# A change to a kernel

A Trainium2 kernel in raw Bass. Each change is traced through the code before it is run; then its result is given, and at the end why.

## The inputs

The reference program's inputs, by name, type and shape:

~~~text
L0_attn_x: float16 [4, 512, 512]
L0_attn_Wq: float16 [512, 512]
L0_attn_Wk: float16 [512, 128]
L0_attn_Wv: float16 [512, 128]
L0_attn_Wo: float16 [512, 512]
L0_ffn_SU_ug: float32 [512]
L0_ffn_SU_dp: float32 [2048]
L0_ffn_Wscale_ug: float32 [4096]
L0_ffn_Wscale_dp: float32 [512]
L0_ffn_W_up: float32 [2048, 512]
L0_ffn_W_gate: float32 [2048, 512]
L0_ffn_W_down: float32 [512, 2048]
L1_attn_Wq: float32 [384, 512]
L1_attn_Wk: float32 [384, 512]
L1_attn_Wv: float32 [384, 512]
L1_attn_Wo: float32 [512, 384]
L1_attn_Wb: float32 [6, 512]
L1_attn_Wa: float32 [6, 512]
L1_attn_Wg: float32 [384, 512]
L1_attn_conv_q: float32 [384, 4]
L1_attn_conv_k: float32 [384, 4]
L1_attn_conv_v: float32 [384, 4]
L1_attn_o_norm_w: float32 [64]
L1_attn_A_log: float32 [6]
L1_attn_dt_bias: float32 [6]
L1_ffn_up_weight: float32 [2048, 512]
L1_ffn_down_weight: float32 [512, 2048]
L1_ffn_up_scale: float32 [2048]
L1_ffn_down_scale: float32 [512]
L1_ffn_output_scale: float32 [1]
~~~

## The kernel

This version passes the check below. Parts that the changes do not touch are left out, as marked.

~~~python
import concourse.bass as bass
from concourse import mybir
from contextlib import ExitStack
F32 = mybir.dt.float32
F16 = mybir.dt.float16
I32 = mybir.dt.int32
ALU = mybir.AluOpType
ACT = mybir.ActivationFunctionType
AX = mybir.AxisListType
P = 128
B, T, D = 4, 512, 512
KT = D // P
TT = T // P
NT = B * TT
NH, NKV = 32, 8
G = NH // NKV
DH = D // NH
VW = 2 * DH
SC = G * TT
INTER = 2048
FT = INTER // P
UG = 2 * FT
NCH = UG // 4
SUM_RAISE = 2048.0
NU = B * NKV
STEPS = SC // 2
BSTEPS = NKV * STEPS
LAG = 9
SLOTS = 4
OT = KT + 1
FFN_STEP = 32
DOWN_END = (8, 16, 24, 32)
OUT_STEP = (17, 19, 28, 35)
Q_STEP, V_STEP, K_STEP = 5, 43, 49
TEND = B * BSTEPS + OUT_STEP[-1] + 4
CHUNKS = (0, 4, 1, 5, 2, 6, 3, 7)
PREP = 1
# ... lines 38 to 47 stand in the diff
DN_ORDER = (0, 2, 3, 4, 5, 6, 7, 1)
def gb_order():
    order = [("xnT", n) for n in range(KT)]
    for t in range(TEND):
        b, m = t // BSTEPS, t % BSTEPS
        if t % 4 == (PREP + 1) % 4 and 0 <= (t - PREP) // 4 < NCH:
            order.append(("sum", (t - PREP) // 4))
        if t in TURN_STEP:
            order.append(("xnT", KT + TURN_STEP.index(t)))
        if 0 <= t - PREP - 2 < NCH * KT:
# ... lines 58 to 78 left out
def misc_order():
    order = [("k", 0), ("q", 0), ("v", 0)]
    for t in range(TEND):
        b, m = t // BSTEPS, t % BSTEPS
        if t % STEPS == 0 and 0 < t <= NU * STEPS:
            order.append(("mT", t // STEPS - 1))
        if t in DN_AT:
            order.append(("dn", DN_AT.index(t)))
        if t % 16 == Q_STEP and t // 16 + 1 < NU // 2:
# ... lines 88 to 95 left out
def shared_buffers(nc, ctx):
    both = ctx.enter_context(nc.sbuf_tensor("both", [P, 2 * KT * 2 * INTER], F16))
    rows = ctx.enter_context(nc.sbuf_tensor("rows", [P, KT * B * T], F16))
    W = {"ug_hi": both[:, 0:KT * 2 * INTER].rearrange("p (k n) -> p k n", k=KT),
# ... lines 100 to 102 left out
    n3 = n2 + HT * D
    W["w1"] = both[:, 0:n1].rearrange("p (i k n) -> p i k n", i=2, k=KT)
    W["up"] = both[:, n1:n2].rearrange("p (k n) -> p k n", k=KT)
    W["down"] = both[:, n2:n3].rearrange("p (k n) -> p k n", k=HT)
    W["wst"] = both[:, n1:2 * n1].bitcast(F32).rearrange("p (k n) -> p k n", k=KT)
    W["xT"] = rows[:, 0:KT * 2 * T].rearrange("p (k i t) -> p k i t", k=KT, i=2)
    W["xb"] = rows[:, KT * 2 * T:].bitcast(F32)
    left, at = both[:, n3:].bitcast(F32), 0
    for name, n in (("cmat", 4 * P), ("dsc", D), ("onw", KW), ("blocks", HD), ("ident16", P // 2), ("cw", NM * CONV),
                    ("usn", HT), ("ab", 2 * LH), ("negA", LH), ("hsel", 2), ("rowm", 1), ("osc", 1), ("am", 3), ("ama", 2),
                    ("pw", 2), ("ipw", 2), ("un", 1), ("unh", 1), ("onec", 1), ("expo", 48), ("st", 6 * TT), ("mv", 2 * TT),
                    ("rs0", TT), ("rs", TT)):
        W[name] = left[:, at:at + n]
        at += n
    W["cmat"] = W["cmat"].rearrange("p (i c) -> p i c", i=4)
    W["cw"] = W["cw"].rearrange("p (m c) -> p m c", m=NM)
    W["ident16"] = W["ident16"].bitcast(F16)
# ... lines 120 to 122 left out
def layer0(nc, d, x1_dram, W):
    ctx = ExitStack()
    with ctx:
        def sb(name, shape, dt):
            return ctx.enter_context(nc.sbuf_tensor(name, shape, dt))
# ... lines 128 to 131 left out
        ident = sb("ident", [P, P], F16)
# ... lines 133 to 137 left out
        wq = sb("wq", [P, KT, NH * DH], F16)
        wk = sb("wk", [P, KT, NKV * DH], F16)
        wv = sb("wv", [P, KT, NKV * DH], F16)
        wo = sb("wo", [P, KT, D], F16)
        ug_hi, ug_lo, xnT = W["ug_hi"], W["ug_lo"], W["xnT"]
        dn = sb("dn", [P, FT, D], F32)
# ... lines 144 to 147 left out
        wsd = sb("wsd", [P, D], F32)
        amax = sb("amax", [P, 2 + 2 * NCH], F32)
        amaxa = sb("amaxa", [P, 1 + NCH], F32)
        powr = sb("powr", [P, 1 + NCH], F32)
        invp = sb("invp", [P, 1 + NCH], F32)
# ... lines 153 to 163 left out
        st = sb("st", [P, NT, 6], F32)
        mv = sb("mv", [P, NT, 2], F32)
        sd = sb("sd", [P, NT], F32)
        rs = sb("rs", [P, NT], F32)
        h = sb("h", [P, FT, T], F32)
        hflat = h[:, :, :].rearrange("p a b -> p (a b)")
        bfly = [hflat[:, i * 2048:(i + 1) * 2048].rearrange("p (k n) -> p k n", k=KT) for i in range(2)]
# ... lines 171 to 182 stand in the diff
        oT = sb("oT", [P, OT, T], F16)
        tg = sb("tg", [P, T], F32)
        fd = sb("fd", [P, 2, D], F32)
        th = sb("th", [P, 2, D], F32)
        xres = sb("xres", [P, 2, D], F16)
# ... lines 188 to 194 stand in the diff
        mags = (th[:, 1, :], fd[:, 1, :])
        def h16(ft, part):
            return h[:, ft, :].bitcast(F16)[:, part * T:(part + 1) * T]
        def dn16(ft, part):
            return dn[:, DN_HOME[ft], :].bitcast(F16)[:, part * D:(part + 1) * D]
        def x16(b):
            return ug_lo[:, :, CHUNKS[2 * b] * 512:(CHUNKS[2 * b] + 1) * 512]
# ... lines 202 to 204 left out
            return dn[:, i, :] if i < FT else fd[:, 0, :]
        S = {n: sem(n) for n in (
            "x_in0", "x_in1", "x_in2", "x_in3", "const_in", "w_in0", "w_in1", "dn_in0", "dn_in1", "proj_in", "wo_in", "had_in", "scal_in",
            "stats", "mvr", "sd_ready", "rs_ready", "xn_ready",
            "amax_ready", "amax_all", "pow_a", "pow_b", "suc_ready", "bf1", "ug_hi_ready", "sc_ready", "dbf", "dn_abs", "dn_sum", "wmax", "wmax_all", "top_in", "top_a", "dn_hi", "row_full", "row_hi", "row_lo",
            "init", "slots_set", "heads_in0", "heads_in1", "heads_in2", "heads_in3",
            "sa_ps", "max_done", "sb_ps", "p_ready", "pv_done", "o_free", "rl_ready", "o_done", "oT_ready",
# ... lines 212 to 219 stand in the diff
        @block.sync
        def _(sp):
            def load_x(b):
                sp.dma_start(x16(b), d["x"][b].rearrange("(t p) n -> p t n", p=P)).then_inc(S[f"x_in{b}"], 16)
            def load_chunk(p):
                if p >= 2:
                    sp.wait_ge(S["bf1"], (p - 1) * 2)
                    sp.wait_ge(S["amax_ready"], p)
                sp.dma_start(wbuf[p % 2], d["ug"][CHUNKS[p]]).then_inc(S[f"w_in{p % 2}"], 16)
            load_x(0)
            sp.dma_start(ident[:, :], d["ident16"]).then_inc(S["const_in"], 16)
            sp.dma_start(onecol[:, :], d["onecol"]).then_inc(S["const_in"], 16)
# ... lines 232 to 243 left out
            def load_heads(u):
                b, g, slot = u // NKV, u % NKV, u % SLOTS
# ... lines 246 to 248 left out
                    sp.wait_ge(S["slots_set"], 2)
                else:
                    sp.wait_ge(S["sb_ps"], (u - SLOTS + 1) * SC)
                for j in range(G):
                    r = 64 * (u % 2) + DH * j
                    sp.dma_start(qs[32 * j:32 * j + DH, slot, :], qst[r:r + DH, u // 2 % 2, :]).then_inc(S[f"heads_in{slot}"], 16)
                    sp.dma_start(ks[32 * j:32 * j + DH, slot, :], kst[DH * g:DH * g + DH, :]).then_inc(S[f"heads_in{slot}"], 16)
# ... lines 256 to 277 stand in the diff
                sp.dma_start(raw[i % 3], src).then_inc(S[f"t_raw{i % 3}"], 16)
            load_heads(0)
            load_heads(1)
            load_chunk(1)
            for t in range(TEND):
                b, m = t // BSTEPS - 1, t % BSTEPS
                if t in (5, 8):
# ... lines 285 to 288 left out
                if t - B * BSTEPS in RAW_AT:
                    load_raw(RAW_AT.index(t - B * BSTEPS))
                if t == 29:
                    sp.dma_start(wo[:, :, :], d["wo"]).then_inc(S["wo_in"], 16)
                if (t - PREP - 2) % 4 == 0 and 2 <= (t - PREP - 2) // 4 + 2 < NCH:
                    load_chunk((t - PREP - 2) // 4 + 2)
                if t % STEPS == STEPS - 2 and 1 < t // STEPS + 2 < NU:
                    load_heads(t // STEPS + 2)
# ... lines 297 to 310 left out
        def _(pool):
# ... lines 312 to 315 left out
            pool.memset(vaug[:, :, :, :, :], 1.0).then_inc(S["init"], 1)
            def all_reduce(c):
                pool.wait_ge(S["amax_ready"], c + 1)
                pool.partition_all_reduce(amaxa[:, c:c + 1], amax[:, c:c + 1], P,
                                          bass.bass_isa.ReduceOp.max).then_inc(S["amax_all"], 1)
# ... lines 321 to 331 left out
                    pool.tensor_tensor(row32, row32, mags[ft % 2], ALU.add).then_inc(S["dn_sum"], 1)
            def low_rows(b, ft):
                k = b * FT + ft
                pool.wait_ge(S["row_hi"], k + 1)
                pool.wait_ge(S["row_lo"], k)
                pool.tensor_tensor(h16(ft, 1), row32, h16(ft, 0), ALU.subtract).then_inc(S["row_lo"], 1)
            def residual(n):
# ... lines 339 to 344 stand in the diff
            down_sums()
            pool.wait_ge(S["dn_sum"], FT - 1)
            pool.wait_ge(S["bf1"], 2 * DN_BEGIN)
            for k in range(len(DN_STEPS)):
                dn_pair(k)
            for t in range(FFN_STEP + 2, TEND):
                b, m = t // BSTEPS, t % BSTEPS
                if b == B and m == 3:
                    pool.wait_ge(S["gb_full"], GO["gu", B - 1, UG - 1] + 1)
# ... lines 354 to 368 stand in the diff
        def _(v):
            def statistics(b):
                v.wait_ge(S[f"x_in{b}"], 16)
                for tt in range(TT):
                    v.bn_stats(st[:, b * TT + tt, :], x16(b)[:, tt, :]).then_inc(S["stats"], 1)
                for tt in range(b * TT, (b + 1) * TT):
                    v.wait_ge(S["stats"], tt + 1)
# ... lines 376 to 410 left out
            def chunk_max(p):
                v.wait_ge(S[f"w_in{p % 2}"], 16 * (p // 2 + 1))
# ... lines 413 to 421 left out
            def bound_inputs():
                v.wait_ge(S["amax_ready"], NCH + 1)
                v.tensor_tensor(amax[:, 1 + NCH:1 + 2 * NCH], amax[:, 1:1 + NCH], amax[:, 1:1 + NCH], ALU.mult).then_inc(S["top_in"], 1)
                v.wait_ge(S["dn_sum"], FT - 1)
                v.tensor_reduce(amax[:, 1 + 2 * NCH:2 + 2 * NCH], row32, AX.X, ALU.max,
# ... lines 427 to 431 left out
            def read_bounds(bank):
                v.tensor_reduce(top[:, 0:2], bank[:, 1:1 + NCH].rearrange("p (a s) -> p s a", s=2), AX.X, ALU.max).then_inc(S["top_a"], 1)
                v.tensor_scalar(top[:, 3:4], bank[:, 1 + NCH:2 + NCH], wmxa[:, 1:2], 1e-30, ALU.mult, ALU.max).then_inc(S["top_a"], 1)
            def bound_scales():
# ... lines 436 to 443 left out
                v.tensor_scalar(fsc[:, :], topr[:, 0:1], topr[:, 1:2], float(2 * D) / ROW_TOP / DOWN_TOP, ALU.mult, ALU.mult).then_inc(S["top_a"], 1)
                v.wait_ge(S["top_a"], 9)
                v.tensor_scalar(sudn[:, :], sud[:, :], topi[:, 1:2], DOWN_TOP * float(INTER) ** -0.5, ALU.mult, ALU.mult).then_inc(S["top_a"], 1)
            def chunk_scales(p):
# ... lines 448 to 451 left out
                if p == NCH - 1:
# ... lines 453 to 467 left out
            def gate_scales():
                v.tensor_tensor(usc[:, :].rearrange("p (c n) -> p c n", c=NCH), wsc[:, :].rearrange("p (c n) -> p c n", c=NCH),
                                powr[:, 1:1 + NCH].rearrange("p (c n) -> p c n", n=1).to_broadcast([P, NCH, UG // NCH]),
                                ALU.mult).then_inc(S["sc_ready"], 1)
                v.wait_ge(S["sc_ready"], 1)
                v.tensor_scalar(usc[:, :], usc[:, :], powr[:, 0:1], float(D) ** -0.5 / SUM_RAISE, ALU.mult, ALU.mult).then_inc(S["sc_ready"], 1)
# ... lines 474 to 478 left out
                v.tensor_scalar(hsc[:, :], hsc[:, :], topi[:, 0:1], ROW_TOP / (2 * D), ALU.mult, ALU.mult).then_inc(S["sc_ready"], 1)
            def row_max(n):
                v.wait_ge(S["sa_ps"], n + 1)
                u, i = divmod(n, SC)
                qt, j = divmod(i, G)
                v.tensor_reduce(mS[:, u % 2, qt, 32 * j + DH:32 * j + DH + 1], SA[n % 2][:, :], AX.X,
                                ALU.max).then_inc(S["max_done"], 1)
            def q_aug(u):
                v.wait_ge(S["mb_full"], MB["mT", u] + 1)
                v.wait_ge(S[f"heads_in{u % SLOTS}"], 128 * (u // SLOTS + 1))
                if u >= 2:
                    v.wait_ge(S["sb_ps"], (u - 1) * SC)
                v.tensor_tensor(qB[:, u % 2, :], qs[:, u % SLOTS, :], MISC[:, :].bitcast(F16)[:, 0:T],
                                ALU.subtract).then_inc(S["mb_took"], 1)
# ... lines 493 to 516 left out
                v.wait_ge(S["mb_took"], k)
                v.scalar_tensor_tensor(dn16(ft, 1), MISC[:, :], sudn[:, ft:ft + 1], dn16(ft, 0),
                                       ALU.mult, ALU.subtract).then_inc(S["mb_took"], 1)
            def to_tokens(u):
                v.wait_ge(S["pv_done"], (u + 1) * TT)
                if u:
                    v.wait_ge(S["o_done"], u)
                v.transpose(oblk[:, :, :].rearrange("p c d -> p (c d)"), OB[:, :]).then_inc(S["o_free"], 1)
# ... lines 525 to 531 stand in the diff
                v.tensor_tensor(otok[:, :, DH * (g % 2):DH * (g % 2) + DH], oblk[:, :, 0:DH],
                                rl[:, :].rearrange("p (c d) -> p c d", d=1).to_broadcast([P, SC, DH]),
                                ALU.mult).then_inc(S["o_done"], 1)
            def to_features(u):
                pair = u // 2
                v.wait_ge(S["o_done"], u + 1)
                if pair >= OT:
                    v.wait_ge(S["mb_full"], MB["wo", ((pair - OT) // KT) * TT + TT - 1] + 1)
                v.transpose(oT[:, pair % OT, :], otok[:, :, :].rearrange("p c d -> p (c d)")).then_inc(S["oT_ready"], 1)
# ... lines 541 to 548 left out
            def second_gate(n):
                v.wait_ge(S["th_ready"], n + 1)
                v.scalar_tensor_tensor(th[:, n % 2, :], th[:, n % 2, :], 1.0, fd[:, n % 2, :],
                                       ALU.add, ALU.mult).then_inc(S["g2_done"], 1)
            def gated(n):
                v.wait_ge(S["g2_done"], n + 1)
                v.wait_ge(S["mb_full"], MB["wo", n] + 1)
# ... lines 556 to 573 stand in the diff
                v.wait_ge(S["pow_a"], POW_END + 2)
                v.reciprocal(ipw, pw).then_inc(S["pow_a"], 1)
                v.wait_ge(S["pow_a"], POW_END + 3)
                v.tensor_scalar(ipw[:, 0:1], ipw[:, 0:1], WRAISE, None, ALU.mult).then_inc(S["pow_a"], 1)
                v.tensor_scalar(W["un"], pw[:, 0:1], 1.0 / (WRAISE * XRAISE), None, ALU.mult).then_inc(S["pow_b"], 1)
                v.tensor_scalar(W["unh"], pw[:, 0:1], 0.5 / (WRAISE * XRAISE), None, ALU.mult).then_inc(S["pow_b"], 1)
            def weight_low(kt):
                v.wait_ge(S["t_w1h"], kt + 1)
# ... lines 582 to 592 stand in the diff
                v.wait_ge(S["x_in0"], X_END)
                for tt in range(TT):
                    v.bn_stats(W["st"][:, tt, :], nx[:, tt, :]).then_inc(S["stats"], 1)
                v.wait_ge(S["stats"], NT + TT)
                for tt in range(TT):
                    v.bn_aggr(W["mv"][:, tt, :], W["st"][:, tt, :]).then_inc(S["mvr"], 1)
                v.wait_ge(S["mvr"], NT + TT)
                v.tensor_scalar(W["rs0"], W["mv"][:, :, 1], 1e-5, XRAISE ** -2, ALU.add, ALU.mult).then_inc(S["t_rs0"], 1)
            def next_scale():
                v.wait_ge(S["t_rs"], 1)
                for tt in range(TT):
                    v.tensor_scalar(nx[:, tt, :], nx[:, tt, :], W["mv"][:, tt, 0:1], W["rs"][:, tt:tt + 1], ALU.subtract,
                                    ALU.mult).then_inc(S["xn_ready"], 1)
            def next_split():
                v.wait_ge(S["sb_ps"], NU * SC)
                for tt in range(TT):
                    v.wait_ge(S["xn_ready"], NT + tt + 1)
                    v.tensor_copy(nxh[:, tt, :], nx[:, tt, :]).then_inc(S["t_xh"], 1)
                for tt in range(TT):
                    v.wait_ge(S["t_xh"], tt + 1)
                    v.tensor_tensor(nxl[:, tt, :], nx[:, tt, :], nxh[:, tt, :], ALU.subtract).then_inc(S["t_xl"], 1)
            v.wait_ge(S["init"], 4)
            for t in range(TEND):
# ... lines 616 to 619 left out
                if r == 2 and 0 <= p < NCH:
                    chunk_scales(p)
                    if p == NCH - 1:
                        gate_scales()
                if 0 <= t - PREP - 3 < NCH * KT:
                    low_half(t - PREP - 3)
                if t < NU * STEPS:
                    row_max(2 * t)
                    row_max(2 * t + 1)
                if r == 0 and 0 <= p < NCH:
                    chunk_max(p)
                    if p == NCH - 1:
# ... lines 632 to 670 stand in the diff
        @block.scalar
        def _(a):
            a.wait_ge(S["const_in"], 32)
            a.wait_ge(S["slots_set"], 1)
            a.activation(ks[:, :, :], qs[:, :, :], ACT.Identity, bias=onecol[:, :]).then_inc(S["slots_set"], 1)
            a.wait_ge(S["init"], 2)
            def deviations(b):
# ... lines 678 to 680 left out
            def evict_x(n):
# ... lines 682 to 685 left out
                a.activation(xnT[:, kt, b * T:(b + 1) * T], GB[k % 2][:, :].bitcast(F16)[:, 0:T],
# ... lines 687 to 709 left out
            def evict_k(b):
                a.wait_ge(S["mb_full"], MB["k", b] + 1)
                if b:
                    for slot in range(SLOTS):
                        a.wait_ge(S[f"heads_in{slot}"], 128 * (b * NKV // SLOTS))
                a.activation(kst[:, :], MISC[:, :], ACT.Copy).then_inc(S["mb_took"], 1)
            def evict_q(i):
# ... lines 717 to 720 left out
                a.activation(qst[:, i % 2, :], MISC[:, :], ACT.Copy).then_inc(S["mb_took"], 1)
            def evict_v(b):
                a.wait_ge(S["mb_full"], MB["v", b] + 1)
                if b >= 2:
                    a.wait_ge(S["pv_done"], (b - 1) * NKV * TT)
                a.activation(vaug[:, b % 2, :, :, 0:DH], MISC[:, :].rearrange("p (t g c) -> p t g c", t=TT, g=NKV),
                             ACT.Copy).then_inc(S["mb_took"], 1)
            def exps(n):
# ... lines 729 to 731 left out
                a.activation(probs[:, n % (2 * G), :], SB[n % 2][:, :], ACT.Exp,
                             scale=float(DH) ** -0.5).then_inc(S["p_ready"], 1)
# ... lines 734 to 750 left out
            def weight_high():
                a.wait_ge(S["pow_a"], POW_END + 4)
                for kt in range(KT):
                    a.activation(w1h[:, kt], W["wst"][:, kt], ACT.Copy, scale=W["ipw"][:, 0:1]).then_inc(S["t_w1h"], 1)
            def raw_sign(i):
                a.wait_ge(S[f"t_raw{i % 3}"], 16 * (i // 3 + 1))
                a.wait_ge(S["t_w1l"], KT)
                dst = W["up"][:, i] if i < KT else W["down"][:, KT * (i - KT):KT * (i - KT) + KT].rearrange("p h n -> p (h n)")
                a.activation(dst, raw[i % 3], ACT.Sign).then_inc(S["t_sign"], 1)
            def next_evict(kt):
                a.wait_ge(S["t_turn"], kt + 1)
                a.activation(W["xT"][:, kt].rearrange("p a b -> p (a b)"), (SA + SB)[kt][:, :].bitcast(F16), ACT.Copy).then_inc(S["t_took"], 1)
# ... lines 763 to 772 left out
            for t in range(TEND):
# ... lines 774 to 776 left out
                if 0 <= t - LAG < NU * STEPS:
                    exps(2 * (t - LAG))
                    exps(2 * (t - LAG) + 1)
                if t in TURN_STEP:
                    evict_x(KT + TURN_STEP.index(t))
                if 0 <= t - PREP - 2 < NCH * KT:
# ... lines 783 to 790 left out
                if t % 16 == Q_STEP + 1 and t // 16 + 1 < NU // 2:
# ... lines 792 to 795 left out
                    evict_k(b + 1)
                if b and m - 1 in DOWN_END:
                    tanh_down((b - 1) * TT + DOWN_END.index(m - 1))
                if b == B and m == 9:
                    weight_high()
                if b == B and m == 10:
                    a.wait_ge(S["const_in"], CONST_END)
# ... lines 803 to 811 stand in the diff
            def turn_x(n):
                (b, kt), k = divmod(n, KT), GO["xnT", n]
                pe.wait_ge(S["xn_ready"], (b + 1) * TT)
                if k >= 2:
                    pe.wait_ge(S["gb_took"], k - 1)
                bk = GB[k % 2][:, :].bitcast(F16)
                for tt in range(TT):
                    mm = pe.transpose(bk[:, tt * P:(tt + 1) * P], xn(b)[:, tt, kt * P:(kt + 1) * P], ident[:, :])
                mm.then_inc(S["gb_full"], 1)
            def sum_maxima(p):
# ... lines 822 to 826 left out
                if p == NCH - 1:
                    pe.wait_ge(S["top_in"], 2)
                w = 1 if p < NCH - 1 else NCH + 2
# ... lines 830 to 845 left out
            def xnb(b, kt):
                return xnT[:, kt, b * T:(b + 1) * T]
# ... lines 848 to 859 left out
            def project_v(b):
                pe.wait_ge(S["mb_took"], MB["v", b])
                for tt in range(TT):
                    for kt in range(KT):
                        mm = pe.matmul(MISC[:, tt * P:(tt + 1) * P], xnT[:, kt, b * T + tt * P:b * T + (tt + 1) * P],
                                       wv[:, kt, :], start=kt == 0, stop=kt == KT - 1)
                mm.then_inc(S["mb_full"], 1)
            def project_o(n):
                b, tt = divmod(n, TT)
                pe.wait_ge(S["mb_took"], MB["wo", n])
                pe.wait_ge(S["oT_ready"], (b + 1) * KT)
# ... lines 871 to 876 left out
            def turn_maxima(u):
                pe.wait_ge(S["mb_took"], MB["mT", u])
                pe.wait_ge(S["max_done"], (u + 1) * SC)
                bk = MISC[:, :].bitcast(F16)
# ... lines 881 to 883 left out
            def score_a(n):
                u, i = divmod(n, SC)
# ... lines 886 to 888 left out
            def score_b(n):
                u, i = divmod(n, SC)
                kt, j = divmod(i, G)
                pe.matmul(SB[n % 2][:, :], ks[32 * j:32 * j + 32, u % SLOTS, kt * P:(kt + 1) * P],
                          qB[32 * j:32 * j + 32, u % 2, :], start=True, stop=True).then_inc(S["sb_ps"], 1)
            def four_scores(t):
                first, second = t < NU * STEPS, t >= LAG
                if first and t % STEPS == 0:
                    u = t // STEPS
                    pe.wait_ge(S[f"heads_in{u % SLOTS}"], 128 * (u // SLOTS + 1))
                if second and (t - LAG) % STEPS == 0:
                    pe.wait_ge(S["mb_took"], MB["mT", (t - LAG) // STEPS] + 1)
                if first and t:
                    pe.wait_ge(S["max_done"], 2 * t)
                if second and t > LAG:
                    pe.wait_ge(S["p_ready"], 2 * (t - LAG))
# ... lines 905 to 907 left out
                if second:
                    score_b(2 * (t - LAG))
                    score_b(2 * (t - LAG) + 1)
            def weigh(w):
                u, kt = divmod(w, TT)
                b, g = divmod(u, NKV)
                pe.wait_ge(S["p_ready"], G * w + G)
                if kt == 0 and u:
                    pe.wait_ge(S["o_free"], u)
                if kt == 0 and g == 0:
                    pe.wait_ge(S["mb_took"], MB["v", b] + 1)
                for j in range(G):
                    mm = pe.matmul(OB[32 * j:32 * j + 32, :], vaug[:, b % 2, kt, g, :], probs[:, (G * w + j) % (2 * G), :],
                                   start=kt == 0, stop=kt == TT - 1)
                mm.then_inc(S["pv_done"], 1)
# ... lines 923 to 949 left out
            def turn_next():
                pe.wait_ge(S["max_done"], NU * SC)
                pe.wait_ge(S["p_ready"], NU * SC)
                pe.wait_ge(S["t_xl"], TT)
                for kt in range(KT):
                    bk = (SA + SB)[kt][:, :].bitcast(F16)
                    for i, x in enumerate((nxh, nxl)):
                        for tt in range(TT):
                            mm = pe.transpose(bk[:, i * T + tt * P:i * T + (tt + 1) * P], x[:, tt, kt * P:(kt + 1) * P], ident[:, :])
                    mm.then_inc(S["t_turn"], 1)
            for n in range(KT):
                turn_x(n)
            pe.wait_ge(S["proj_in"], 48)
            pe.wait_ge(S["gb_took"], KT)
            project_k(0)
            project_q(0)
            project_v(0)
            for t in range(TEND):
# ... lines 968 to 975 stand in the diff
                    sum_maxima((t - PREP) // 4)
                if t in TURN_STEP:
                    turn_x(KT + TURN_STEP.index(t))
                if 0 <= t - PREP - 2 < NCH * KT:
# ... lines 980 to 993 stand in the diff
                    project_v(b + 1)
                if m == K_STEP and b + 1 < B:
# ... lines 996 to 1001 stand in the diff
MT = KW // P
NM = 3 * MT
HH = 3
NW1 = 4 * KW + 2 * LH
CONV = 4
BS = 32
NB = P // BS
# ... lines 1009 to 1015 left out
XRAISE, WRAISE = 64.0, 128.0
# ... lines 1017 to 1046 left out
def layer1(nc, d, x1_dram, lt_dram, s_dram, t_dram, out_dram, W):
    VI, AI = bank_order()
    ctx = ExitStack()
    with ctx:
        def sb(name, shape, dt=F32):
            return ctx.enter_context(nc.sbuf_tensor(name, shape, dt))
# ... lines 1053 to 1058 left out
        ident, upto, after, ones = (cmat[:, i, :] for i in range(4))
        w1, up, down = W["w1"], W["up"], W["down"]
        wo1 = sb("wo1", [P, MT, D])
        cw, usn, dsc, onw, ab, negA, un, unh = (W[n] for n in ("cw", "usn", "dsc", "onw", "ab", "negA", "un", "unh"))
        hid = sb("hid", [P, 2, HT, T], F16)
        xT, st, mv, rs0, rs = (W[n] for n in ("xT", "st", "mv", "rs0", "rs"))
        pre = sb("pre", [P, 2, CONV - 1 + T])
        ca = W["xb"][:, MT * T:MT * T + T]
        ct = sb("ct", [P, T])
        r32 = sb("r32", [P, T])
        sil = sb("sil", [P, NM, T])
        yT = W["xb"][:, 0:MT * T].rearrange("p (m n) -> p m n", m=MT)
# ... lines 1071 to 1094 left out
        res = sb("res", [P, 2, D])
# ... lines 1096 to 1102 left out
        def diagonal(t, i, turned):
            base, pitch = t[:, 0:1, 0:1], HB * BS + HB
            inner = [[0, i], [BS, i]] if turned else [[BS, i], [1, i]]
            return bass.AP(base.tensor, base.offset + (i if turned else 0), [base.ap[0], [pitch, 2]] + inner)
        def solved(i):
            base = t_t[:, 0:1, 0:1]
            return bass.AP(base.tensor, base.offset + i, [base.ap[0], [HB * BS + HB, 2], [BS, i]])
# ... lines 1110 to 1112 left out
        ROW = T // 2
# ... lines 1114 to 1136 left out
        S = {n: sem("l1_" + n) for n in sum(OWN.values(), []) + [
            "wo_in", "pads"]}
# ... lines 1139 to 1141 left out
        def hb(col, n):
            return col.rearrange("p (h c) -> p h c", c=1).to_broadcast([P, col.shape[-1], n])
        def over(mat, n):
            return mat.rearrange("p (h c) -> p h c", h=1).to_broadcast([P, n, P])
# ... lines 1146 to 1149 left out
        def _(sp):
# ... lines 1151 to 1153 left out
            for b in range(B):
# ... lines 1155 to 1174 left out
                for tt in range(TT):
                    sp.dma_start(lsys[tt * SYS:(tt + 1) * SYS],
                                 bass.AP(lt_dram.tensor, tt * LH * (P + 1) * P,
# ... lines 1178 to 1182 left out
                for pair in range(2):
                    for i in range(2):
                        sp.dma_start(Tc[i][:, 2 * pair:2 * pair + 2],
                                     bass.AP(t_dram.tensor, (i * TT + 2 * pair) * SYS * BS * BS,
# ... lines 1187 to 1200 left out
        def _(pool):
# ... lines 1202 to 1214 left out
            for b in range(B):
# ... lines 1216 to 1259 left out
                def onto_diagonal(tt):
# ... lines 1261 to 1264 left out
                    for i, dst in enumerate((Tm, TTm)):
                        pool.tensor_tensor(dst[tt % 2].rearrange("p h (c j) -> p h c j", c=HD // BS),
                                           Tc[i][:, tt, :, :].rearrange("p h (c j) -> p h c j", c=1).to_broadcast([P, LH, HD // BS, BS]),
                                           blocks[:, :].rearrange("p (h c j) -> p h c j", h=1, c=HD // BS).to_broadcast([P, LH, HD // BS, BS]),
# ... lines 1269 to 1282 left out
        def _(v):
            def x_stats(n):
# ... lines 1285 to 1291 left out
                v.tensor_scalar(rs0[:, :], mv[:, :, 1], 1e-5, XRAISE ** -2, ALU.add, ALU.mult).then_inc(S["rs0_r"], 1)
# ... lines 1293 to 1305 left out
            for b in range(B):
# ... lines 1307 to 1311 left out
                def conv(m):
# ... lines 1313 to 1316 left out
                    for i in range(1, CONV):
                        if i > 1:
                            v.wait_ge(S["conv"], n * (CONV - 1) + i - 1)
                        v.scalar_tensor_tensor(c[:, :], src[:, i:i + T], cw[:, cm, i:i + 1], c[:, :], ALU.mult,
# ... lines 1321 to 1327 left out
                def scale_down(tt):
                    w = b * TT + tt
                    v.wait_ge(S["down_full"], w + 1)
                    v.tensor_tensor(gate2(tt), split(fbank[tt % 2][:, :]), split(dsc[:, :]), ALU.mult).then_inc(S["fd_r"], 1)
# ... lines 1332 to 1346 left out
                v.tensor_tensor(z[:, :, :], bk[:, 0:TT * 2 * LH].rearrange("p (t c) -> p t c", t=TT),
                                ab[:, :].rearrange("p (t c) -> p t c", t=1).to_broadcast([P, TT, 2 * LH]),
# ... lines 1349 to 1364 left out
                v.tensor_tensor(gg, spl, negA[:, :].rearrange("p (t c) -> p t c", t=1).to_broadcast([P, TT, LH]),
# ... lines 1366 to 1387 left out
                def invert_blocks():
# ... lines 1389 to 1391 left out
                    v.tensor_tensor(lsys, lsys, ssol[:, :].rearrange("p (j i) -> p j i", j=1).to_broadcast([TT * SYS, BS, BS]),
# ... lines 1393 to 1402 left out
                    for c in range(0, HB, SLICE):
                        w = HB - c
                        v.wait_ge(S["sub"], n)
                        v.tensor_tensor(block3(SLICE, HB, w),
                                        t_t[:, c:c + SLICE, c:HB].rearrange("p x (y z) -> p x y z", y=1).to_broadcast([TT * SYS, SLICE, HB, w]),
                                        lsys[:, c:HB, HB:BS].rearrange("p z (x y) -> p x y z", x=1).to_broadcast([TT * SYS, SLICE, HB, w]),
# ... lines 1409 to 1413 left out
                    for i in range(0, HB, SLICE):
                        w = i + SLICE
                        v.wait_ge(S["sub"], n)
                        v.tensor_tensor(block3(HB, SLICE, w),
                                        half[:, :, 0:w].rearrange("p x (y z) -> p x y z", y=1).to_broadcast([TT * SYS, HB, SLICE, w]),
                                        t_t[:, HB:HB + w, HB + i:HB + i + SLICE].rearrange("p z (x y) -> p x y z", x=1).to_broadcast([TT * SYS, HB, SLICE, w]),
# ... lines 1420 to 1453 left out
                for tt in range(TT + 1):
# ... lines 1455 to 1483 left out
                    if rec:
                        cur, nxt = rt % 2, (rt + 1) % 2
                        v.wait_ge(S["gcs_r"], (b + 1) * 2)
                        v.tensor_tensor(ssS[:, :, :], S_[:, cur, :, :], gcs[:, rt, :].rearrange("p (h c) -> p h c", c=1).to_broadcast([P, MT, HD]),
# ... lines 1488 to 1530 left out
        def _(a):
            def turn_x(n, kts):
                for kt in kts:
                    a.wait_ge(S["a_full"], AI[n, "xT", kt] + 1)
                    a.activation(xT[:, kt, :, :].rearrange("p a b -> p (a b)"), abank[AI[n, "xT", kt] % 3][:, :].bitcast(F16), ACT.Copy).then_inc(S["a_took"], 1)
            a.wait_ge(S["pads"], 1)
            for b in range(B):
# ... lines 1538 to 1540 left out
                def hidden(ht):
# ... lines 1542 to 1548 left out
                    a.activation(r32s(ht), fbank[ht % 2][:, :], ACT.Relu, scale=usn[:, ht:ht + 1]).then_inc(S["r32_r"], 1)
                    a.activation(hid[:, 0, ht, :], fbank[ht % 2][:, :], ACT.Relu, scale=usn[:, ht:ht + 1]).then_inc(S["r32_r"], 1)
# ... lines 1551 to 1561 left out
                def evict_pre(m):
# ... lines 1563 to 1569 left out
                    a.activation(cas[m % 3][:, :], pre[:, m % 2, 0:T], ACT.Copy, scale=cw[:, ORDER[m], 0:1]).then_inc(S["tap"], 1)
# ... lines 1571 to 1667 left out
        def _(pe):
            def turn_x(n, kts):
                for kt in kts:
                    past(pe, "a_took", AI[n, "xT", kt] - 2)
                    pe.wait_ge(S["xl_r"], n * TT)
                    bk = abank[AI[n, "xT", kt] % 3][:, :].bitcast(F16)
                    for i, t in enumerate((XH[n], XL[n])):
                        for tt in range(TT):
                            mm = pe.transpose(bk[:, i * T + tt * P:i * T + (tt + 1) * P], t[:, tt, kt * P:(kt + 1) * P], ident16[:, :])
                    mm.then_inc(S["a_full"], 1)
            for b in range(B):
# ... lines 1679 to 1740 left out
                three(bk[0:2 * LH, :], lambda i, kt: w1[:, i, kt, 4 * KW:NW1], x_half).then_inc(S["a_full"], 1)
                def pre_tile(m):
                    bk = afill("pre", m)
                    three(bk[:, :], lambda i, kt: w1[:, i, kt, ORDER[m] * P:(ORDER[m] + 1) * P], x_half).then_inc(S["a_full"], 1)
# ... lines 1745 to 1830 left out
                for tt in range(TT + 1):
# ... lines 1832 to 1880 left out
                    if rec:
                        rk = slice(rt * P, (rt + 1) * P)
                        bk = vfill("gate", rt)
                        three(bk[:, 0:KW], lambda i, kt: xT[:, kt, i, rk], lambda j, kt: w1[:, j, kt, 3 * KW:4 * KW]).then_inc(S["v_full"], 1)
# ... lines 1885 to 1926 left out
def host_layout(i):
# ... lines 1928 to 1931 left out
    def cols(a):
        return c(a.reshape(-1, P).T)
# ... lines 1934 to 1939 left out
    wo = a["L0_attn_Wo"].reshape(KT, 2, G, DH, D).transpose(0, 2, 1, 3, 4)
    o["wo"] = c(rows(wo.reshape(D, D)))
    ug = np.concatenate([a["L0_ffn_W_up"], a["L0_ffn_W_gate"]], 0).T
    o["ug"] = c(rows(ug).reshape(P, KT, NCH, 512).transpose(2, 0, 1, 3))
    o["down"] = c(rows(a["L0_ffn_W_down"].T))
# ... lines 1945 to 1948 left out
    w1 = np.concatenate([a[n] for n in ("L1_attn_Wq", "L1_attn_Wk", "L1_attn_Wv", "L1_attn_Wg", "L1_attn_Wb", "L1_attn_Wa")], 0)
    o["w1"] = c(rows(w1.T))
    o["wo1"] = c(rows(a["L1_attn_Wo"].T))
    conv = np.concatenate([a[n] for n in ("L1_attn_conv_q", "L1_attn_conv_k", "L1_attn_conv_v")], 0)
    o["cw"] = c(rows(conv))
    o["upw"] = c(rows(a["L1_ffn_up_weight"].T))
    o["downw"] = c(rows(a["L1_ffn_down_weight"].T))
    o["up_scale"] = cols(a["L1_ffn_up_scale"])
# ... lines 1957 to 1974 left out
    one[DH::32] = 1.0
    o["onecol"] = one
    return o
def kernel(**inputs):
# ... lines 1979 to 1985 left out
    out = nc.dram_tensor("out_x", (B, TT, P, D), F32, kind="ExternalOutput").ap()
    x1 = nc.dram_tensor("x1_scratch", (B, TT, P, D), F32, kind="Internal").ap()
# ... lines 1988 to 1990 left out
    with ExitStack() as kept:
        W = shared_buffers(nc, kept)
# ... lines 1993 to 1995 left out
    return np.asarray(r.results[0]["out_x"]).reshape(B, T, D)
~~~

## The check

Each version is built for the chip and then run in the instruction-level simulator with its race detector on. The run must end, and the outputs must be finite and agree with the reference within bounds. A version can fail by a data race, a semaphore race, a deadlock, NaN or inf, wrong values, a read of memory that it has not written, or a refusal by the build. The simulator fills memory that was never written with NaN and refuses most reads of bytes that still belong to an earlier tile.

## Change 1, to the kernel above

~~~diff
--- before.py
+++ after.py
@@ -38,10 +38,10 @@
 DN_AT = (45, 46, 47, 51, 52, 55, 57, 58, 59, 60, 61, 62, 63, 65, 66, 67)
 DN_BEGIN = 6
 ABS_STEP = 8
-RAW_AT = (12, 18, 21, 23, 24, 25, 26, 27)
-SIGN_AT = (17, 18, 22, 23, 24, 26, 28, 30)
-XT_STEP = 20
+RAW_AT = (11, 12, 13, 21, 23, 24, 25, 26)
+SIGN_AT = (18, 19, 20, 21, 22, 23, 26, 27)
 LOW_FIRST = 6
+DIVIDE_FIRST = 5
 ROW_TOP = 2.0 ** 14
 DOWN_TOP = 2.0 ** 18
 TURN_STEP = tuple(range(3, 3 + 2 * (B - 1) * KT, 2))
@@ -171,12 +171,13 @@
         wbuf = [hflat[:, i * 2048:(i + 1) * 2048].rearrange("p (k n) -> p k n", k=KT) for i in range(2, 4)]
         qk = sb("qk", [P, 2 * SLOTS, T], F16)
         qs, ks = qk[:, 0:SLOTS], qk[:, SLOTS:]
-        qst = sb("qst", [P, 2, T], F16)
+        qv = sb("qv", [P, 4 * T + 2 * TT * NKV * VW], F16)
+        qst = qv[:, 0:2 * T].rearrange("p (i t) -> p i t", i=2)
         kst = sb("kst", [P, T], F16)
-        qB = sb("qB", [P, 2, T], F16)
+        qB = qv[:, 2 * T:4 * T].rearrange("p (i t) -> p i t", i=2)
         mS = sb("mS", [P, 2, TT, P], F16)
         probs = sb("probs", [P, 2 * G, T], F16)
-        vaug = sb("vaug", [P, 2, TT, NKV, VW], F16)
+        vaug = qv[:, 4 * T:].rearrange("p (i t g c) -> p i t g c", i=2, t=TT, g=NKV)
         rl = sb("rl", [P, SC], F32)
         oblk = sb("oblk", [P, SC, 32], F32)
         otok = sb("otok", [P, SC, 32], F16)
@@ -188,7 +189,7 @@
         x1 = th
         row32 = th[:, 0, :]
         qkf = qk[:, :, :].rearrange("p a b -> p (a b)")
-        raw = (probs[:, :, :].rearrange("p a b -> p (a b)").bitcast(F32), W["xb"], qkf.bitcast(F32))
+        raw = (probs[:, :, :].rearrange("p a b -> p (a b)").bitcast(F32), qv[:, :].bitcast(F32), W["xb"])
         nx = W["xb"].rearrange("p (t n) -> p t n", t=TT)
         nxh, nxl = (qkf[:, i * TT * D:(i + 1) * TT * D].rearrange("p (t n) -> p t n", t=TT) for i in range(2))
         w1h, w1l = W["w1"][:, 0], W["w1"][:, 1]
@@ -212,8 +213,8 @@
             "mb_full", "mb_took", "gb_full", "gb_took", "tanh_ready", "th_ready", "g2_done",
             "x1_ready", "x1_out0", "x1_out1", "xres_in0", "xres_in1",
             "t_raw0", "t_raw1", "t_raw2", "t_pads", "t_rs0", "t_rs", "t_xh", "t_xl", "t_turn", "t_took", "t_mh", "t_m", "t_ma",
-            "t_w1h", "t_w1l", "t_sign", "t_negA", "t_col")}
-        CONST_END, X_END, W_END = 16 * (2 + 12), 16 * 2, 16 * (NCH // 2 + 1)
+            "t_w1h", "t_w1l", "t_sign", "t_negA", "t_col", "t_dcol", "t_dsc")}
+        CONST_END, X_END, W_END = 16 * (2 + 11), 16 * 2, (16 * (NCH // 2 + 1), 16 * (NCH // 2 + 2))
         POW_END, SUN_END = 1 + 2 * (1 + NCH), 1
         MB, GO = misc_order(), gb_order()
         block = ctx.enter_context(nc.Block())
@@ -256,22 +257,21 @@
             def tail_constants():
                 sp.wait_ge(S["gb_full"], GO["gu", B - 1, UG - 1] + 1)
                 for i in range(2):
-                    sp.dma_start(W["wst"][:, 2 * i:2 * i + 2], d["w1"][:, 2 * i:2 * i + 2]).then_inc(S[f"w_in{i}"], 16)
-                for i in range(2):
                     sp.wait_ge(S[f"x1_out{i}"], 16 * 2)
                 sp.dma_start(nx, x1_dram[0].rearrange("t p n -> p t n")).then_inc(S["x_in0"], 16)
+                sp.dma_start(W["wst"][:, 0:2], d["w1"][:, 0:2]).then_inc(S["w_in0"], 16)
+                sp.dma_start(W["usn"], d["up_scale"]).then_inc(S["w_in1"], 16)
+                sp.dma_start(W["wst"][:, 2:4], d["w1"][:, 2:4]).then_inc(S["w_in1"], 16)
                 for n, k in (("ident16", "ident16"), ("cmat", "cmat"), ("rowm", "rowm"), ("blocks", "blocks"), ("hsel", "hsel"),
-                             ("cw", "cw"), ("usn", "up_scale")):
+                             ("cw", "cw")):
                     sp.dma_start(W[n], d[k]).then_inc(S["const_in"], 16)
                 for n, k in (("dsc", "down_scale"), ("onw", "onw"), ("ab", "ab_bias"), ("negA", "a_log"), ("osc", "out_scale")):
                     sp.dma_start(W[n], d[k].partition_broadcast(P)).then_inc(S["const_in"], 16)
             def load_raw(i):
                 if i == 0:
                     sp.wait_ge(S["pv_done"], NU * TT)
-                if i == 1:
+                if i == 2:
                     sp.wait_ge(S["t_xl"], TT)
-                if i == 2:
-                    sp.wait_ge(S["t_turn"], KT)
                 if i >= 3:
                     sp.wait_ge(S["t_sign"], i - 2)
                 src = d["upw"][:, i] if i < KT else d["downw"][:, KT * (i - KT):KT * (i - KT) + KT].rearrange("p h n -> p (h n)")
@@ -339,6 +339,15 @@
                 pool.wait_ge(S["mb_took"], MB["wo", n] + 1)
                 pool.wait_ge(S[f"xres_in{n % 2}"], 16 * (n // 2 + 1))
                 pool.tensor_tensor(x1[:, n % 2, :], fd[:, n % 2, :], xres[:, n % 2, :], ALU.add).then_inc(S["x1_ready"], 1)
+            def divide(u):
+                g = u % NKV
+                pool.wait_ge(S["rl_ready"], u + 1)
+                pool.wait_ge(S["o_done"], u)
+                if g % 2 == 0:
+                    pool.wait_ge(S["oT_ready"], u // 2)
+                pool.tensor_tensor(otok[:, :, DH * (g % 2):DH * (g % 2) + DH], oblk[:, :, 0:DH],
+                                   rl[:, :].rearrange("p (c d) -> p c d", d=1).to_broadcast([P, SC, DH]),
+                                   ALU.mult).then_inc(S["o_done"], 1)
             all_reduce(0)
             pool.wait_ge(S["wmax"], 2)
             pool.partition_all_reduce(wmxa[:, :], wmx[:, :], P, bass.bass_isa.ReduceOp.max).then_inc(S["wmax_all"], 1)
@@ -354,15 +363,18 @@
                     pool.memset(W["expo"], -0.5).then_inc(S["t_pads"], 1)
                     pool.memset(W["onec"], 1.0).then_inc(S["t_pads"], 1)
                 if b == B and m == 6:
-                    for c in range(2):
-                        pool.wait_ge(S["t_m"], c + 1)
-                        pool.partition_all_reduce(W["ama"][:, c:c + 1], W["am"][:, c:c + 1], P, bass.bass_isa.ReduceOp.max).then_inc(S["t_ma"], 1)
                     pool.wait_ge(S["t_pads"], 2)
                     pool.wait_ge(S["t_rs0"], 1)
                     pool.tensor_tensor(W["rs"], W["rs0"], W["expo"][:, 0:TT], ALU.pow).then_inc(S["t_rs"], 1)
+                    pool.wait_ge(S["t_m"], 2)
+                    pool.partition_all_reduce(W["ama"], W["am"][:, 0:2], P, bass.bass_isa.ReduceOp.max).then_inc(S["t_ma"], 1)
+                    pool.wait_ge(S["t_dcol"], 1)
+                    pool.tensor_tensor(W["dsc"], W["dsc"], W["ipw"][:, 1:2].to_broadcast([P, D]), ALU.mult).then_inc(S["t_dsc"], 1)
                 fb, fm = (t - 2) // BSTEPS, (t - 2) % BSTEPS
                 if fb < B and fm >= FFN_STEP and t % 2 == 0 and (fb or (fm - FFN_STEP) // 2 >= LOW_FIRST):
                     low_rows(fb, (fm - FFN_STEP) // 2)
+                if t % STEPS == 3 and DIVIDE_FIRST <= t // STEPS - 2 < NU:
+                    divide(t // STEPS - 2)
                 if b and m - 2 in OUT_STEP:
                     residual((b - 1) * TT + OUT_STEP.index(m - 2))
         @block.vector
@@ -525,7 +537,11 @@
             def divide(u):
                 g = u % NKV
                 v.wait_ge(S["o_free"], u + 1)
+                if u > DIVIDE_FIRST:
+                    v.wait_ge(S["o_done"], u)
                 v.reciprocal(rl[:, :].rearrange("p (c d) -> p c d", d=1), oblk[:, :, DH:DH + 1]).then_inc(S["rl_ready"], 1)
+                if u >= DIVIDE_FIRST:
+                    return
                 v.wait_ge(S["rl_ready"], u + 1)
                 if g % 2 == 0 and u:
                     v.wait_ge(S["oT_ready"], u // 2)
@@ -556,18 +572,17 @@
                 v.scalar_tensor_tensor(fd[:, n % 2, :], MISC[:, :], 0.5, th[:, n % 2, :],
                                        ALU.mult, ALU.mult).then_inc(S["mb_took"], 1)
             def weight_max(i):
-                v.wait_ge(S[f"w_in{i}"], W_END)
+                v.wait_ge(S[f"w_in{i}"], W_END[i])
                 v.tensor_reduce(W["am"][:, 2 * i:2 * i + 1], W["wst"][:, 2 * i:2 * i + 2], AX.XY, ALU.max,
                                 apply_absolute_value=True).then_inc(S["t_mh"], 1)
             def weight_maxima():
                 am = W["am"]
                 v.wait_ge(S["t_mh"], 2)
                 v.tensor_tensor(am[:, 0:1], am[:, 0:1], am[:, 2:3], ALU.max).then_inc(S["t_m"], 1)
-                v.wait_ge(S["const_in"], CONST_END)
                 v.tensor_reduce(am[:, 1:2], W["usn"], AX.X, ALU.max, apply_absolute_value=True).then_inc(S["t_m"], 1)
             def weight_scales():
                 ama, pw, ipw = W["ama"], W["pw"], W["ipw"]
-                v.wait_ge(S["t_ma"], 2)
+                v.wait_ge(S["t_ma"], 1)
                 v.tensor_scalar(ama, ama, 1e-30, None, ALU.max).then_inc(S["pow_a"], 1)
                 v.wait_ge(S["pow_a"], POW_END + 1)
                 v.tensor_scalar(pw.bitcast(I32), ama.bitcast(I32), 0x7F800000, None, ALU.bitwise_and).then_inc(S["pow_a"], 1)
@@ -582,11 +597,11 @@
                 v.scalar_tensor_tensor(w1l[:, kt], W["wst"][:, kt], W["ipw"][:, 0:1], w1h[:, kt], ALU.mult, ALU.subtract).then_inc(S["t_w1l"], 1)
             def column_scales():
                 v.wait_ge(S["pow_b"], SUN_END + 2)
+                v.wait_ge(S["const_in"], CONST_END)
+                v.tensor_scalar(W["usn"], W["usn"], W["ipw"][:, 1:2], 0.5, ALU.mult, ALU.mult).then_inc(S["t_col"], 1)
+                v.wait_ge(S["t_col"], 1)
+                v.tensor_scalar(W["ipw"][:, 1:2], W["pw"][:, 1:2], W["osc"], 2.0 / XRAISE, ALU.mult, ALU.mult).then_inc(S["t_dcol"], 1)
                 v.tensor_scalar(W["onw"], W["onw"], W["unh"], float(HD) ** 0.5, ALU.mult, ALU.mult).then_inc(S["t_col"], 1)
-                v.tensor_scalar(W["usn"], W["usn"], W["ipw"][:, 1:2], 0.5, ALU.mult, ALU.mult).then_inc(S["t_col"], 1)
-                v.tensor_scalar(W["dsc"], W["dsc"], W["osc"], 2.0 / XRAISE, ALU.mult, ALU.mult).then_inc(S["t_col"], 1)
-                v.wait_ge(S["t_col"], 3)
-                v.tensor_scalar(W["dsc"], W["dsc"], W["pw"][:, 1:2], None, ALU.mult).then_inc(S["t_col"], 1)
                 v.wait_ge(S["t_negA"], 1)
                 v.tensor_scalar(W["negA"], W["negA"], -1.0, None, ALU.mult).then_inc(S["t_negA"], 1)
             def next_stats():
@@ -632,39 +647,37 @@
                         bound_inputs()
                 if r == 1 and 0 <= p < NCH:
                     chunk_pairs(p)
+                if t % STEPS == 0 and 0 < t <= NU * STEPS:
+                    q_aug(t // STEPS - 1)
                 if b < B and m > FFN_STEP and m % 2:
                     gate_mul(b, (m - FFN_STEP) // 2)
                 if t > FFN_STEP + 1 and (t - 2) // BSTEPS < B and (t - 2) % BSTEPS >= FFN_STEP and t % 2 == 0:
                     up_mul((t - 2) // BSTEPS, ((t - 2) % BSTEPS - FFN_STEP) // 2)
                 if t % 2 and 0 <= (t - 3 - FFN_STEP) // 2 < LOW_FIRST:
                     low_rows((t - 3 - FFN_STEP) // 2)
-                if t % STEPS == 0 and 0 < t <= NU * STEPS:
-                    q_aug(t // STEPS - 1)
                 if t % STEPS == 2 and 0 <= t // STEPS - 2 < NU:
                     to_tokens(t // STEPS - 2)
                 if t % STEPS == 3 and 0 <= t // STEPS - 2 < NU:
                     divide(t // STEPS - 2)
                 if t % STEPS == 4 and 0 <= t // STEPS - 2 < NU and t // STEPS % 2:
                     to_features(t // STEPS - 2)
-                if b == B and m in (3, 4):
-                    weight_max(m - 3)
-                if b == B and m == 5:
+                if b == B and m == 3:
+                    next_stats()
+                    weight_max(0)
+                    next_scale()
+                    weight_max(1)
                     weight_maxima()
-                    next_stats()
-                if b == B and m == 6:
-                    weight_scales()
-                if b == B and m == 7:
-                    next_scale()
                 if b and m in DOWN_END:
                     scale_down((b - 1) * TT + DOWN_END.index(m))
                 if b and m - 2 in DOWN_END:
                     second_gate((b - 1) * TT + DOWN_END.index(m - 2))
-                if b == B and m in (9, 12):
-                    for kt in range(2):
-                        weight_low(2 * (m == 12) + kt)
+                if b == B and m == 9:
+                    next_split()
+                    weight_scales()
+                if b == B and m == 12:
+                    for kt in range(KT):
+                        weight_low(kt)
                 if b == B and m == 13:
-                    next_split()
-                if b == B and m == 14:
                     column_scales()
                 if b and m - 1 in OUT_STEP:
                     gated((b - 1) * TT + OUT_STEP.index(m - 1))
@@ -803,9 +816,8 @@
                     a.activation(W["negA"], W["negA"], ACT.Exp).then_inc(S["t_negA"], 1)
                 if t - B * BSTEPS in SIGN_AT:
                     raw_sign(SIGN_AT.index(t - B * BSTEPS))
-                if b == B and m == XT_STEP:
-                    for kt in range(KT):
-                        next_evict(kt)
+            for kt in range(KT):
+                next_evict(kt)
         @block.tensor
         def _(pe):
             pe.wait_ge(S["const_in"], 32)
@@ -968,8 +980,6 @@
                 b, m = t // BSTEPS, t % BSTEPS
                 if t < NU * STEPS + LAG:
                     four_scores(t)
-                if t % 2 and t > LAG and (t - LAG - 2) // 2 < NU * TT:
-                    weigh((t - LAG - 2) // 2)
                 if t % STEPS == 0 and 0 < t <= NU * STEPS:
                     turn_maxima(t // STEPS - 1)
                 if t % 4 == (PREP + 1) % 4 and 0 <= (t - PREP) // 4 < NCH:
@@ -980,14 +990,14 @@
                     transform_ug(t - PREP - 2)
                 if t in DN_AT:
                     transform_dn(DN_AT.index(t))
-                if b == B and m == XT_STEP:
-                    turn_next()
                 for half in range(2):
                     if b and m < FFN_STEP:
                         down_mm((b - 1) * TT + m // 8, 2 * (m % 8) + half)
                     if b < B and m >= FFN_STEP:
                         for r in range(KT * half, KT * half + KT):
                             ffn_mm(b, m - FFN_STEP, r)
+                if t % 2 and t > LAG and (t - LAG - 2) // 2 < NU * TT:
+                    weigh((t - LAG - 2) // 2)
                 if t % 16 == Q_STEP and t // 16 + 1 < NU // 2:
                     project_q(t // 16 + 1)
                 if m == V_STEP and b + 1 < B:
@@ -996,6 +1006,7 @@
                     project_k(b + 1)
                 if b and m in OUT_STEP:
                     project_o((b - 1) * TT + OUT_STEP.index(m))
+            turn_next()
 HD = 64
 LH = 6
 KW = LH * HD
~~~

### Trace

1. The diff, in order.
 - Constants: `RAW_AT` and `SIGN_AT` get new steps, `XT_STEP` goes, `DIVIDE_FIRST = 5` is new.
 - Buffers: `qst`, `qB` and `vaug` become views of one `qv`. `raw` becomes (probs, qv, xb).
 - Semaphores: `t_dcol` and `t_dsc` are new. `CONST_END` is 16*13. `W_END` is a pair.
 - sync: `tail_constants` is reordered, with `usn` now on `w_in1`. The `load_raw` waits change.
 - Pool: a new `divide(u)`. The `m == 6` block now holds rs, one all-reduce, a wait on `t_dcol`, and the `dsc` multiply.
 - Vector: `divide` returns early for u >= 5. Weight, scale and column helpers change. `q_aug` and the tail steps move.
 - scalar and tensor: `next_evict` and `turn_next` move after the loops. `weigh` moves later within a step.

2. Sizes. DH = 512/32 = 16, VW = 32, SC = 16, STEPS = 8, BSTEPS = 64, NU = 32, TEND = 256+35+4 = 295. `qv` has 4*512 + 2*4*8*32 = 4096 F16, which is 2048 F32. `probs` has 8*512 = 4096 F16, and `xb` has 16*512 - 4096 = 4096 F16. All three raw slots therefore hold 2048 F32, one slice of INTER columns. The total is unchanged by packing the three tensors.

3. Can `load_raw(1)` overwrite live `qv` bytes? On the sync queue it follows `load_raw(0)`, which waits `pv_done` >= 128. The last `weigh` has then read `vaug`. It needs `p_ready` 512, hence every `score_b` that reads `qB`. Those scores depend on `heads_in`, whose DMAs read `qst`. This closes. Slot 2 is `xb`. `load_raw(2)` waits `t_xl` >= 4, and the four subtracts are the last printed readers of `nx`. `load_raw(3)` waits `t_sign` >= 1, which frees slot 0.

4. Do the load counts match? `w_in0` carries chunks 0, 2, 4, 6 by position plus one wst half: 5*16 = 80 = `W_END[0]`. `w_in1` carries four chunks, `usn` and one wst half: 6*16 = 96. Two DMAs share that semaphore in flight, and the Trainium skill (DMA: Bandwidth & Descriptors) warns that intermediate counts say nothing of which bytes landed. The wait is for the full total, so both have landed. `const_in` is 2 + 6 + 5 = 13 loads, matching. `weight_maxima` reads `usn` after `t_mh` 2, so after `weight_max(1)` waited 96.

5. The split divide, first trip. u = 5 comes at t%8 == 3, t//8 = 7, so t = 59; Pool's loop starts at 34, so it covers it. Vector increments `o_done` for u = 0..4, giving 5. Pool's `pool.wait_ge(S["o_done"], u)` with u = 5 is met, `rl_ready` 6 follows the reciprocal, and the write to `otok` brings 6. Could Vector rewrite `rl` under Pool? For u = 6 the line `if u > DIVIDE_FIRST: v.wait_ge(S["o_done"], u)` holds it until 6. `oblk` is guarded by `v.wait_ge(S["o_done"], u)` in `to_tokens`. For even u the `oT_ready` wait guards `otok`. The operands are all SBUF, legal for Pool.

6. The split divide, last trip. u = 31 comes at t//8 = 33, so t = 33*8+3 = 267, which is m = 11 of b = 4. u = 30 comes at t = 259, m = 3. The 32nd `o_done` increment therefore comes only from Pool's step t = 267.

7. Pool's block at m = 6 is t = 262, before 267. Its waits in order are `t_pads` 2, `t_rs0` 1, `t_m` 2, then `pool.wait_ge(S["t_dcol"], 1)`. Who gives each? `t_rs0` comes from `next_stats` and `t_m` from `weight_maxima`, both at Vector's m = 3. Those are early enough. `t_dcol` comes from `column_scales`, which Vector calls at `if b == B and m == 13`, t = 269.

8. Can Vector reach t = 269 while Pool stands at t = 262?
 - t = 265 (m = 9): `next_split` waits `sb_ps` 512, which the tensor queue reaches at t = 264. `weigh` for u = 31 needs `o_free` 31, given at Vector's t = 258. `weight_scales` waits `t_ma` 1, which Pool gives before its `t_dcol` wait.
 - t = 266: `to_tokens(31)` waits `o_done` 31. Pool's `divide(30)` ran at t = 259, so this is met.
 - t = 267: `divide(31)` waits `o_done` 31, met, gives `rl_ready` 32, and returns since 31 >= 5.
 - t = 268: t%8 == 4, t//8 - 2 = 31, and 33 % 2 = 1, so `to_features(31)` runs. Its line is `v.wait_ge(S["o_done"], u + 1)`, that is 32.

9. Is there another source for the 32nd `o_done`? The increments are Vector's five for u = 0..4 and Pool's twenty-seven for u = 5..31; 32 needs `divide(31)`. In Pool's loop it is written at t = 267, behind the `t_dcol` wait of t = 262. The Trainium skill's PSUM page states that GpSimdE's queue is strict FIFO, and the wait stands ahead of it in that stream. So Pool waits for Vector's t = 269, and Vector at t = 268 waits for Pool's t = 267. This is a closed cycle with no timing in it.

10. Could `t_dcol` be given elsewhere? The printed increments show only the `ipw` line in `column_scales`, and its only printed call is at m = 13. `column_scales` also needs `pow_b`, from `weight_scales` at m = 9, and `const_in`; neither alters the order. The removed code had Pool waiting at m = 6 only on `t_m` and `t_rs0`, and Vector did every divide, so nothing carried the cycle there.

11. Remaining places, briefly. `dsc` is written by Pool after `t_dcol`, which follows Vector's `CONST_END` wait, so the load has landed. `ipw[:, 1:2]` is rewritten after `t_col` 1, once the `usn` multiply has read it. `turn_next` at the end waits `max_done` and `p_ready` 512 and `t_xl` 4 before reusing the SA and SB banks. `weigh` moving behind the FFN work keeps its own waits on `p_ready`, `o_free` and `mb_took`. Vector's `q_aug` moving earlier keeps `mb_full`, `heads_in` and `sb_ps`.

12. Weighing: no unordered access showed in the traced places before step 262. The cycle between Pool's `t_dcol` wait and Vector's `to_features(31)` is certain on every schedule. The forecast is that the run stops making progress in the tail between the layers, with Pool on `t_dcol` and Vector on `o_done`.

Verdict before the run: it deadlocks (chance of passing: 3 in 100).

### Result

The version deadlocked.

~~~text
DeadlockException: Deadlock detected!
simulate(): machine quiescent with 38 timeline(s) still parked — deadlock:
  core 0 I-1001: parked on SemWait { wait: SyncWait { sync_type: semaphore, id: 182, ant_name: Some("t_dcol"), wait_mode: sem_ge_imm, wait_value: Some(1), wait_reg: None }, receive_overhead_ns: 35 }
  core 0 I-10666: parked on SemWait { wait: SyncWait { sync_type: semaphore, id: 151, ant_name: Some("oT_ready"), wait_mode: sem_ge_imm, wait_value: Some(16), wait_reg: None }, receive_overhead_ns: 29 }
~~~

## Trying a fix

Steps 7 to 9 found this fault: the message's wait for `t_dcol` 1 is Pool's at m = 6. The wait for `oT_ready` 16 is `project_o(12)`, starved by the same cycle because `to_features(31)` never runs. Pool's wait must follow `divide(31)`; both `dsc` lines move together.

~~~diff
--- before.py
+++ after.py
@@ -369,6 +369,4 @@
                     pool.wait_ge(S["t_m"], 2)
                     pool.partition_all_reduce(W["ama"], W["am"][:, 0:2], P, bass.bass_isa.ReduceOp.max).then_inc(S["t_ma"], 1)
-                    pool.wait_ge(S["t_dcol"], 1)
-                    pool.tensor_tensor(W["dsc"], W["dsc"], W["ipw"][:, 1:2].to_broadcast([P, D]), ALU.mult).then_inc(S["t_dsc"], 1)
                 fb, fm = (t - 2) // BSTEPS, (t - 2) % BSTEPS
                 if fb < B and fm >= FFN_STEP and t % 2 == 0 and (fb or (fm - FFN_STEP) // 2 >= LOW_FIRST):
@@ -376,4 +374,7 @@
                 if t % STEPS == 3 and DIVIDE_FIRST <= t // STEPS - 2 < NU:
                     divide(t // STEPS - 2)
+                if b == B and m == 13:
+                    pool.wait_ge(S["t_dcol"], 1)
+                    pool.tensor_tensor(W["dsc"], W["dsc"], W["ipw"][:, 1:2].to_broadcast([P, D]), ALU.mult).then_inc(S["t_dsc"], 1)
                 if b and m - 2 in OUT_STEP:
                     residual((b - 1) * TT + OUT_STEP.index(m - 2))
~~~

Pool now issues `divide(31)` at m = 11 before it waits for `t_dcol` at m = 13, so Vector passes `to_features(31)` and reaches `column_scales`. The next Pool work, `residual(12)` at m = 19, is not needed before then, and the semaphore counts stay the same. The remaining risk is a second fault that the deadlock hid in the rearranged tail: the raw slots, the late `turn_next`, or a left-out user of `t_dsc`. Chance of passing: 82 in 100.

The patched version passed the check.

The run confirms that Pool passes `divide(31)` and that the moved tail ends with accepted values in the simulator; it was not run on a chip. The patch cures the fault: all of units 5 to 31 stay on Pool, and no wait is added. It gives up only the early place of the `dsc` multiply, whose input comes no earlier than Vector's m = 13. Leaving unit 31's multiply on Vector would be another place to mend.

## Why change 1 failed

A count that one in-order queue waits for must not be owed by another queue behind a wait that only a later instruction of the first, one that stands after its own wait, can end. This follows from program order and from where the increments stand. Before change 1, Vector did every divide and `t_dcol` did not exist. A chip would hang too (not run): the Trainium skill's PSUM page calls the GpSimdE and VectorE queues strict FIFO.

The trace in hindsight. The forecast of a deadlock was right, and steps 7 to 9 decided it. Recounted, 5 + 27 = 32 holds.

Step 10 is false in "Pool waiting at m = 6 only on `t_m` and `t_rs0`": the old block also had `pool.wait_ge(S["t_pads"], 2)`. Its conclusion stands.

The deadlock bears out that `t_dcol` has no earlier source on an unseen line. Vector on `o_done`, from step 12, fits but is not among the parks printed. Step 11's passages on `dsc`, `ipw` and `turn_next` lie behind the hang, so the first run does not test them. The patched version keeps `ipw` and `turn_next` as they were and moves only the `dsc` multiply, to Pool's m = 13, and it passes in the simulator. The moves of `weigh` and `q_aug` act from the early steps on, so they did run before the hang.

To carry over. When work moves to another engine's in-order queue, place its last trip among that queue's waits, and check that no earlier wait there needs something the old engine issues only after consuming that trip's result.
